# A change to a kernel

A Trainium2 kernel in raw Bass for eight cores. Each change is traced through the code before it is run; then its result is given, and at the end why.

## The inputs

From the reference program:

~~~python
kernel_name = 'mk_recurrent_d1_jaxref_1024_8ab2b6'
def setup_inputs(seed: int = 0):
    np.random.seed(seed)
    _w = jnp.asarray
    def _L0_attn_setup():
        import jax, jax.numpy as jnp
        import numpy as np
        D_MODEL = 1024
        NUM_HEADS = 16
        D_K = D_MODEL // NUM_HEADS
        ROPE_THETA = 10000.0
        def _apply_rope(t):
            S, dk = (t.shape[-2], t.shape[-1])
            inv_freq = 1.0 / ROPE_THETA ** (jnp.arange(0, dk, 2) / dk)
            angles = jnp.outer(jnp.arange(S), inv_freq)
            cos = jnp.repeat(jnp.cos(angles), 2, axis=-1).astype(t.dtype)
            sin = jnp.repeat(jnp.sin(angles), 2, axis=-1).astype(t.dtype)
            t_even = t[..., 0::2]
            t_odd = t[..., 1::2]
            t_rot = jnp.stack([-t_odd, t_even], axis=-1).reshape(t.shape)
            return t * cos + t_rot * sin
        key = jax.random.key(seed)
        kx, kq, kk, kv, ko = jax.random.split(key, 5)
        B, S = (4, 2048)
        std = (2.0 / (D_MODEL + D_MODEL)) ** 0.5
        def w(k):
            return jax.random.truncated_normal(k, -3.0, 3.0, (D_MODEL, D_MODEL), jnp.float32) * std
        return {'x': jax.random.normal(kx, (B, S, D_MODEL), jnp.float32), 'Wq': w(kq), 'Wk': w(kk), 'Wv': w(kv), 'Wo': w(ko)}
    _L0_attn_in = _L0_attn_setup()
    def _L0_ffn_setup():
        import jax, jax.numpy as jnp
        import numpy as np
        B, S, H, F, G = (8, 2048, 1024, 4096, 128)
        EPS = 1e-05
        def _dequant(q, scales, g):
            K, N = q.shape
            w = (q.astype(jnp.float32) - 128.0).reshape(K // g, g, N) * scales[:, None, :]
            return w.reshape(K, N)
        key = jax.random.key(seed)
        ks = jax.random.split(key, 8)
        x = jax.random.normal(ks[0], (B, S, H), dtype=jnp.float32)
        ln_gamma = jnp.ones((H,), jnp.float32)
        ln_beta = jnp.zeros((H,), jnp.float32)
        fc1_q = jax.random.randint(ks[1], (H, F), 0, 256, dtype=jnp.int32)
        fc2_q = jax.random.randint(ks[2], (F, H), 0, 256, dtype=jnp.int32)
        fc1_scales = jax.random.uniform(ks[3], (H // G, F), jnp.float32) * 0.02 + 0.001
        fc2_scales = jax.random.uniform(ks[4], (F // G, H), jnp.float32) * 0.02 + 0.001
        fc1_bias = jax.random.normal(ks[5], (F,), jnp.float32) * 0.02
        fc2_bias = jax.random.normal(ks[6], (H,), jnp.float32) * 0.02
        return {'x': x, 'ln_gamma': ln_gamma, 'ln_beta': ln_beta, 'fc1_q': fc1_q, 'fc1_scales': fc1_scales, 'fc1_bias': fc1_bias, 'fc2_q': fc2_q, 'fc2_scales': fc2_scales, 'fc2_bias': fc2_bias}
    _L0_ffn_in = _L0_ffn_setup()
    _d = {
        "L0_attn_x": _L0_attn_in["x"],
        "L0_attn_Wq": _L0_attn_in["Wq"],
        "L0_attn_Wk": _L0_attn_in["Wk"],
        "L0_attn_Wv": _L0_attn_in["Wv"],
        "L0_attn_Wo": _L0_attn_in["Wo"],
        "L0_ffn_ln_gamma": _L0_ffn_in["ln_gamma"],
        "L0_ffn_ln_beta": _L0_ffn_in["ln_beta"],
        "L0_ffn_fc1_q": _L0_ffn_in["fc1_q"],
        "L0_ffn_fc1_scales": _L0_ffn_in["fc1_scales"],
        "L0_ffn_fc1_bias": _L0_ffn_in["fc1_bias"],
        "L0_ffn_fc2_q": _L0_ffn_in["fc2_q"],
        "L0_ffn_fc2_scales": _L0_ffn_in["fc2_scales"],
        "L0_ffn_fc2_bias": _L0_ffn_in["fc2_bias"],
    }
    _x0 = _d["L0_attn_x"]
    _d["L0_attn_x"] = jax.random.normal(jax.random.fold_in(jax.random.key(seed), 1), (8, 2048, 1024), dtype=_x0.dtype)
    del _x0
    return _d
~~~

## The kernel

This version passes the check below. Parts that the changes do not touch are left out, as marked.

~~~python
import numpy as np
import ml_dtypes
from contextlib import ExitStack
import concourse.bass as bass
import concourse.mybir as mybir
from concourse.bass_utils import run_bass_kernel_spmd
F32 = mybir.dt.float32
BF16 = mybir.dt.bfloat16
I32 = mybir.dt.int32
AF = mybir.ActivationFunctionType
ALU = mybir.AluOpType
AX = mybir.AxisListType
S = 2048
D = 1024
H = 16
DK = 64
F = 4096
NT = S // 128
NCH = D // 128
NFC = F // 128
NP = H // 2
EPS = 1e-5
LN8 = float(np.log(0.125))
BASE = 16896
TOP = 229344
class Eng:
    def __init__(self, sem):
        self.sem = sem
        self.n = 0
        self.items = []
        self.seen = {}
    def do(self, fn):
        self.items.append(fn)
    def tick(self, fn):
        self.n += 1
        self.items.append(lambda e: fn(e).then_inc(self.sem, 1))
        return (self.sem, self.n)
    def wait(self, *toks):
        for tok in toks:
            if tok is None:
                continue
            sem, v = tok
            if self.seen.get(sem.num, 0) >= v:
                continue
            self.seen[sem.num] = v
            self.items.append(lambda e, sem=sem, v=v: e.wait_ge(sem, v))
    def dma(self, slot, out, in_):
        slot.n += 16
        self.items.append(lambda e: e.dma_start(out=out, in_=in_).then_inc(slot.sem, 16))
        return (slot.sem, slot.n)
class Slot:
    def __init__(self, sem):
        self.sem = sem
        self.n = 0
def fap(t, dims, offset=0):
    return bass.AP(t, offset, [[t.shape[1], 128]] + [list(d) for d in dims])
def build_nc():
    nc = bass.Bass("TRN2", target_bir_lowering=False)
    nc.sbuf_base = TOP
    x_d = nc.dram_tensor("x", [S, D], F32, kind="ExternalInput")
    wq_d = nc.dram_tensor("wq", [NP * 128, D], F32, kind="ExternalInput")
    wk_d = nc.dram_tensor("wk", [NP * 128, D], F32, kind="ExternalInput")
    wv_d = nc.dram_tensor("wv", [D, D], F32, kind="ExternalInput")
    wo_d = nc.dram_tensor("wo", [D, D], F32, kind="ExternalInput")
    gam_d = nc.dram_tensor("ln_gamma", [128, NCH], F32, kind="ExternalInput")
    bet_d = nc.dram_tensor("ln_beta", [128, NCH], F32, kind="ExternalInput")
    q1_d = nc.dram_tensor("fc1_q", [NFC * 128, D], I32, kind="ExternalInput")
    s1_d = nc.dram_tensor("fc1_scales", [NFC, D], F32, kind="ExternalInput")
    b1_d = nc.dram_tensor("fc1_bias", [128, NFC], F32, kind="ExternalInput")
    q2_d = nc.dram_tensor("fc2_q", [F, D], I32, kind="ExternalInput")
    s2_d = nc.dram_tensor("fc2_scales", [NFC, D], F32, kind="ExternalInput")
    b2_d = nc.dram_tensor("fc2_bias", [D], F32, kind="ExternalInput")
    ths_d = nc.dram_tensor("ths", [128, S], F32, kind="ExternalInput")
    thc_d = nc.dram_tensor("thc", [128, S], F32, kind="ExternalInput")
    idn_d = nc.dram_tensor("ident", [128, 128], F32, kind="ExternalInput")
    msk_d = nc.dram_tensor("cmask", [128, 128], F32, kind="ExternalInput")
    out_d = nc.dram_tensor("out", [S, D], F32, kind="ExternalOutput")
    y_d = nc.dram_tensor("y_spill", [8 * 128, NFC * 256], BF16, kind="Internal")
    w1_d = nc.dram_tensor("w1_deq", [NFC * 128, D], BF16, kind="Internal")
    w2_d = nc.dram_tensor("w2_deq", [F, D], BF16, kind="Internal")
    g2_d = nc.dram_tensor("g2_row", [16, 128], F32, kind="Internal")
    def at(name, cols, dt, off):
        return nc.alloc_sbuf_tensor_at(name, [128, cols], dt, offset=off).ap().tensor
    pos = [BASE]
    def const(name, cols, dt, size):
        off = pos[0]
        pos[0] += (cols * size + 31) // 32 * 32
        return at(name, cols, dt, off)
# ... lines 89 to 93 left out
    idn_f = const("idn_f", 128, F32, 4)
    msk = const("msk", 128, BF16, 2)
    ones64 = const("ones64", 64, BF16, 2)
    hsel = const("hsel", 32, BF16, 2)
    ones_row = const("ones_row", 128, BF16, 2)
# ... lines 99 to 106 left out
    ln8 = const("ln8", 1, F32, 4)
    nm = const("nm", 2, F32, 4)
    nm2 = const("nm2", 4, F32, 4)
    stb = const("stb", 2, BF16, 2)
    negub = const("negub", NP, F32, 4)
    def region(size):
        off = pos[0]
        pos[0] += size
        assert pos[0] <= TOP, pos[0]
        return off
    RA, RB, RC = region(32768), region(32768), region(32768)
    RD = region(16384)
    RE = region(20480)
    RF = region(12288)
    RG = region(18432)
    RH = region(8192)
    RI = region(8192)
    RK = region(20480)
    xn = at("xn", NCH * S, BF16, RA)
    v_tm = at("v_tm", NT * D, BF16, RB)
    o_fm = at("o_fm", NP * S, BF16, RC)
    qb = [[at(f"qk{i}{j}", S, BF16, RD + 8192 * i + 4096 * j) for j in range(2)] for i in range(2)]
    raw = [at(f"raw{j}", S, BF16, RE + 4096 * j) for j in range(2)]
    swp = [at(f"swp{j}", S, BF16, RE + 8192 + 4096 * j) for j in range(2)]
    sq = at("sq", S, BF16, RE + 16384)
# ... lines 132 to 134 left out
    cos_t = at("cos_t", S, BF16, RI)
    sin_t = at("sin_t", S, BF16, RI + 4096)
# ... lines 137 to 143 left out
    xnb = [at(f"xnb{i}", D, BF16, RK + 16384 + 2048 * i) for i in range(2)]
    wv = [at(f"wv{p}", NCH * 256, BF16, RC + 4096 * (4 + p)) for p in range(4)]
    ths = at("ths_sb", S, F32, RG)
    thc = at("thc_sb", S, F32, RG + 8192)
    g2_rep = at("g2_rep", S, BF16, RI)
    w2a = at("w2a", 16 * D, BF16, RB)
    w2b = at("w2b", 16 * D, BF16, RD)
    w1t = [at(f"w1t{i}", D, BF16, RH + 2048 * i) for i in range(4)]
# ... lines 152 to 157 left out
    with ExitStack() as es:
        def sem(name):
            return es.enter_context(nc.semaphore(name))
        PE, VE, SC, GP, SP = (Eng(sem(n)) for n in ("cPE", "cVE", "cSC", "cGP", "cSP"))
        def slot(name):
            return Slot(sem(name))
        ps = [es.enter_context(nc.psum_tensor(f"ps{i}", [128, 1024], F32)) for i in range(4)]
        fb = [ps[3][:, 0:512], ps[3][:, 512:1024]]
        sl_c, sl_cp, sl_cm = slot("sC"), slot("sCP"), slot("sCM")
        sl_x = [slot(f"sX{i}") for i in range(8)]
        sl_s0 = [slot(f"sS0{i}") for i in range(4)]
        sl_th = slot("sTH")
        sl_wv = [slot(f"sWV{i}") for i in range(4)]
        sl_w = [slot(f"sW{i}") for i in range(2)]
        sl_sw = [slot(f"sSW{i}") for i in range(2)]
        sl_dl = [slot(f"sDL{i}") for i in range(3)]
# ... lines 174 to 184 left out
        heavy = [False]
        def later(n, fn):
            put_off.append((now[0] + n, fn))
        def step():
            now[0] += 1
            heavy[0] = False
            due = [p for p in put_off if p[0] <= now[0]]
            for p in due:
                put_off.remove(p)
            for p in due:
                p[1]()
# ... lines 196 to 203 left out
        t_eps = GP.tick(lambda e: e.memset(eps[:], EPS))
        GP.wait(t_eps)
        GP.do(lambda e: e.memset(hsel[0:64, 0:1], 1.0))
        t_gp0 = GP.tick(lambda e: e.memset(hsel[64:128, 1:2], 1.0))
        def load_wqk(m, wait=None):
            GP.wait(wait)
            GP.dma(sl_w[m % 2], wqk[m % 2][0][:], wq_d[128 * m:128 * (m + 1), :])
            return GP.dma(sl_w[m % 2], wqk[m % 2][1][:], wk_d[128 * m:128 * (m + 1), :])
# ... lines 212 to 214 left out
        def load_x(t):
            if t >= 8:
                SP.wait(t_xn[t - 8])
            t_x[t] = SP.dma(sl_x[t % 8], xbuf[t % 8][:], x_d[128 * t:128 * (t + 1), :])
# ... lines 219 to 231 left out
        def norm(t):
            xb, xo = xbuf[t % 8], xnb[t % 2]
            VE.wait(t_r1[t])
            tok = VE.tick(lambda e: e.tensor_scalar(
                nb[:, t:t + 1], mv[:, 2 * t:2 * t + 1], r1[:, t:t + 1], -1.0, ALU.mult, ALU.mult))
            SC.wait(tok, t_T.get(t - 2))
            t_xn[t] = SC.tick(lambda e: e.activation(
                xo[:], xb[:], AF.Identity, bias=nb[:, t:t + 1], scale=r1[:, t:t + 1]))
        def transp(t):
            xo = xnb[t % 2]
            pt = fb[t % 2].bitcast(BF16)
            PE.wait(t_xn[t], t_idn, t_ev.get(t - 2))
            for fc in range(NCH):
                fn = (lambda fc: lambda e: e.transpose(
                    pt[:, 128 * fc:128 * (fc + 1)], xo[:, 128 * fc:128 * (fc + 1)], idn[:]))(fc)
                if fc < NCH - 1:
                    PE.do(fn)
                else:
                    t_T[t] = PE.tick(fn)
        def to_xn(t):
            pt = fb[t % 2].bitcast(BF16)
            SC.wait(t_T[t])
            t_ev[t] = SC.tick(lambda e: e.activation(
                fap(xn, [[S, NCH], [1, 128]], offset=128 * t),
                pt.rearrange("p (a b) -> p a b", b=128), AF.Copy))
        f_free = {0: None, 1: None}
        f_next = [0]
        t_raw, t_sq, t_nq, t_swap, t_rope = {}, {}, {}, {}, {}
        t_sqf = [None]
        t_last_s = {}
        t_unit = {}
        t_wv, t_v, t_vmm = {}, {}, {}
        t_nm, t_neg, t_row, t_stb, t_trn = {}, {}, {}, {}, {}
        def take_bank():
            b = f_next[0] % 2
            f_next[0] += 1
            PE.wait(f_free[b])
            return b
        def side_bank():
            b = f_next[0] % 2
            PE.wait(f_free[b])
            return b
        def unit(m, j, tg, bank=None, free=None):
            state = {}
            def one(fc):
                if fc == 0:
                    if bank is None:
                        state["b"] = take_bank()
                        state["p"] = fb[state["b"]]
                    else:
                        PE.wait(free)
                        state["p"] = bank
                    PE.wait(t_wqk[m], t_ev[4 * tg + 3])
                p = state["p"]
                w = wqk[m % 2][j]
                fn = (lambda e: e.matmul(p, w[:, 128 * fc:128 * (fc + 1)],
                                         xn[:, S * fc + 512 * tg:S * fc + 512 * (tg + 1)],
                                         start=(fc == 0), stop=(fc == NCH - 1)))
                if fc < NCH - 1:
                    PE.do(fn)
                    return
                tok = PE.tick(fn)
                t_unit[(m, j, tg)] = tok
                VE.wait(tok, t_rope.get((m - 1, j)))
                t_raw[(m, j, tg)] = VE.tick(lambda e: e.tensor_copy(raw[j][:, 512 * tg:512 * (tg + 1)], p))
                if bank is None:
                    f_free[state["b"]] = t_raw[(m, j, tg)]
                if tg == 3:
                    swap(m, j)
                    square(m, j)
                    later(3 if m == 1 else 5, lambda: rope(m, j))
                    if j == 1 and m + 2 < NP:
                        t_wqk[m + 2] = load_wqk(m + 2, tok)
            return [(1.0, (lambda fc: lambda: one(fc))(fc)) for fc in range(NCH)]
        def load_wv(p):
            t_wv[p] = GP.dma(sl_wv[p], fap(wv[p], [[256, NCH], [1, 256]]),
                             bass.AP(wv_d, 256 * p, [[D, 128], [128 * D, NCH], [1, 256]]))
        def v_unit(p, t2, bank=None, free=None, put=None):
            state = {}
            def one(u, fc):
                t = 2 * t2 + u
                if (u, fc) == (0, 0):
                    if bank is None:
                        state["b"] = take_bank()
                        state["p"] = fb[state["b"]]
                    else:
                        PE.wait(free)
                        state["p"] = bank
                    PE.wait(t_wv[p], t_ev[2 * t2 + 1])
                z = state["p"]
                fn = (lambda e: e.matmul(
                    z[:, 256 * u:256 * (u + 1)], xn[:, S * fc + 128 * t:S * fc + 128 * (t + 1)],
                    wv[p][:, 256 * fc:256 * (fc + 1)], start=(fc == 0), stop=(fc == NCH - 1)))
                if (u, fc) != (1, NCH - 1):
                    PE.do(fn)
                    return
                tok = PE.tick(fn)
                t_vmm[p] = tok
                def out():
                    VE.wait(tok)
                    t_v[(p, t2)] = VE.tick(lambda e: e.tensor_copy(
                        fap(v_tm, [[D, 2], [1, 256]], offset=2 * D * t2 + 256 * p),
                        z.rearrange("p (a b) -> p a b", b=256)))
                    if bank is None:
                        f_free[state["b"]] = t_v[(p, t2)]
                if put is None:
                    out()
                else:
                    put(out)
            return [(0.5, (lambda u, fc: lambda: one(u, fc))(u, fc)) for u in range(2) for fc in range(NCH)]
        def swap(m, j):
            SP.wait(t_raw[(m, j, 3)], t_rope.get((m - 1, j)))
            for a, b in ((0, 32), (32, 0), (64, 96), (96, 64)):
                t_swap[(m, j)] = SP.dma(sl_sw[j], swp[j][a:a + 32, :], raw[j][b:b + 32, :])
        def square(m, j):
            VE.wait(t_raw[(m, j, 3)], t_sqf[0])
            t_sq[(m, j)] = VE.tick(lambda e: e.tensor_mul(sq[:], raw[j][:], raw[j][:]))
        def norm_mm(m, j):
            b = side_bank()
            src = sqb if (m, j) == (0, 1) else sq
            PE.wait(t_sq[(m, j)], t_gp0)
            for tg in range(4):
                fn = (lambda tg: lambda e: e.matmul(
                    ps[3][32 * tg:32 * (tg + 1), 512 * b:512 * (b + 1)], hsel[:],
                    src[:, 512 * tg:512 * (tg + 1)], start=True, stop=True,
                    tile_position=(0, 32 * tg), skip_group_check=True))(tg)
                if tg < 3:
                    PE.do(fn)
                else:
                    tok = PE.tick(fn)
            if src is sq:
                t_sqf[0] = tok
            VE.wait(tok)
            if j == 0:
                VE.wait(t_trn.get(m - 1))
            t_nm[(m, j)] = VE.tick(lambda e: e.reduce_max(nm[:, j:j + 1], fb[b], axis=AX.X))
            f_free[b] = t_nm[(m, j)]
        def bound_rows(m):
            b = side_bank()
            PE.wait(t_nm[(m, 0)], t_nm[(m, 1)], t_c)
            PE.do(lambda e: e.transpose(ps[3][0:1, 512 * b:512 * b + 128], nm[:, 0:1], idn_f[:]))
            tok = PE.tick(lambda e: e.transpose(ps[3][0:1, 512 * b + 128:512 * b + 256], nm[:, 1:2], idn_f[:]))
            t_trn[m] = tok
            VE.wait(tok)
            tok = VE.tick(lambda e: e.reduce_max(
                nm2[0:1, 0:2], ps[3][0:1, 512 * b:512 * b + 256].rearrange("p (a b) -> p a b", b=128), axis=AX.X))
            f_free[b] = tok
            VE.wait(tok)
            tok = VE.tick(lambda e: e.tensor_scalar(
                nm2[0:1, 2:3], nm2[0:1, 0:1], nm2[0:1, 1:2], 1e-18, ALU.mult, ALU.max))
            SC.wait(tok, t_gp0)
            tok = SC.tick(lambda e: e.activation(nm2[0:1, 3:4], nm2[0:1, 2:3], AF.Ln))
            SC.wait(tok)
            tok = SC.tick(lambda e: e.activation(nm2[0:1, 2:3], nm2[0:1, 3:4], AF.Exp, scale=0.5,
                                                 bias=ln8[0:1, 0:1]))
            VE.wait(tok)
            t_stb[m] = VE.tick(lambda e: e.tensor_scalar(
                stb[0:1, 0:1], nm2[0:1, 2:3], 1.0, -1.0, ALU.add, ALU.mult))
        def bound_bc(m):
            b = side_bank()
            PE.wait(t_stb[m])
            tok = PE.tick(lambda e: e.matmul(fb[b][:, 0:1], ones_row[0:1, :], stb[0:1, 0:1], start=True, stop=True))
            VE.wait(tok)
            t_neg[m] = VE.tick(lambda e: e.tensor_copy(negub[:, m:m + 1], fb[b][:, 0:1]))
            f_free[b] = t_neg[m]
        def rope(m, j):
            def by_sin():
                heavy[0] = True
                VE.wait(t_swap[(m, j)], t_cos)
                VE.do(lambda e: e.tensor_mul(swp[j][:], swp[j][:], sin_t[:]))
            def by_cos():
                heavy[0] = True
                tok = VE.tick(lambda e: e.tensor_mul(raw[j][:], raw[j][:], cos_t[:]))
                later(max(1, 1 + 20 * (m - 1) - now[0]), lambda: add(tok))
            def add(tok):
                heavy[0] = True
                VE.wait(tok, t_last_s.get(m - 2))
                t_rope[(m, j)] = VE.tick(lambda e: e.tensor_add(qb[m % 2][j][:], raw[j][:], swp[j][:]))
            by_sin()
            later(1, by_cos)
        load_wv(0)
        for t in range(1, 8):
            load_x(t)
        load_c = [(idn_f, idn_d[:]), (gam, gam_d[:]), (bet, bet_d[:]), (b1, b1_d[:]),
# ... lines 416 to 419 left out
        def qk0(j, tg):
            p = ps[2][:, 512 * j:512 * (j + 1)]
            PE.wait(t_wqk[0], t_ev[4 * tg + 3], t_raw.get((0, j, tg - 1)))
            for fc in range(NCH):
                fn = (lambda fc: lambda e: e.matmul(
                    p, wqk[0][j][:, 128 * fc:128 * (fc + 1)], xn[:, S * fc + 512 * tg:S * fc + 512 * (tg + 1)],
                    start=(fc == 0), stop=(fc == NCH - 1)))(fc)
                if fc < NCH - 1:
                    PE.do(fn)
                else:
                    tok = PE.tick(fn)
            t_unit[(0, j, tg)] = tok
        def raw0(j, tg):
            VE.wait(t_unit[(0, j, tg)])
            t_raw[(0, j, tg)] = VE.tick(lambda e: e.tensor_copy(
                raw[j][:, 512 * tg:512 * (tg + 1)], ps[2][:, 512 * j:512 * (j + 1)]))
            SP.wait(t_raw[(0, j, tg)])
            for a, b in ((0, 32), (32, 0), (64, 96), (96, 64)):
                t_s0[tg] = SP.dma(sl_s0[tg], swp[j][a:a + 32, 512 * tg:512 * (tg + 1)],
                                  raw[j][b:b + 32, 512 * tg:512 * (tg + 1)])
        t_rope0 = {}
        def square0(tg):
            lo, hi = 512 * tg, 512 * (tg + 1)
            for j in range(2):
                dst = (sq, sqb)[j]
                VE.wait(t_raw[(0, j, tg)])
                t_sq[(0, j)] = VE.tick((lambda j, dst: lambda e: e.tensor_mul(
                    dst[:, lo:hi], raw[j][:, lo:hi], raw[j][:, lo:hi]))(j, dst))
        def rope0(tg):
            lo, hi = 512 * tg, 512 * (tg + 1)
            VE.wait(t_s0[tg], t_cos)
            toks = []
            for j in range(2):
                VE.do((lambda j: lambda e: e.tensor_mul(swp[j][:, lo:hi], swp[j][:, lo:hi], sin_t[:, lo:hi]))(j))
                toks.append(VE.tick((lambda j: lambda e: e.tensor_mul(
                    raw[j][:, lo:hi], raw[j][:, lo:hi], cos_t[:, lo:hi]))(j)))
            for j in range(2):
                VE.wait(toks[j])
                t_rope[(0, j)] = VE.tick((lambda j: lambda e: e.tensor_add(
                    qb[0][j][:, lo:hi], raw[j][:, lo:hi], swp[j][:, lo:hi]))(j))
            t_rope0[tg] = t_rope[(0, 1)]
        def v0(t2, put):
            for _, fn in v_unit(0, t2, bank=ps[t2 % 2][:, 0:512], free=t_v.get((0, t2 - 2)), put=put):
                fn()
        for t in range(NT + 2):
# ... lines 465 to 476 left out
            if t == 12:
                GP.wait(t_x[12])
                load_wv(1)
                t_wqk[1] = load_wqk(1)
# ... lines 481 to 512 left out
        def g2_chain():
            VE.wait(t_c, t_r1[NT - 1])
            tok = VE.tick(lambda e: e.tensor_mul(g2t[:], r1[:], r1[:]))
            VE.wait(tok)
            tok = VE.tick(lambda e: e.tensor_mul(g2t[:], g2t[:], fap(mv, [[2, NT]], offset=1)))
            SC.wait(tok)
            tok = SC.tick(lambda e: e.activation(lnv[:], g2t[:], AF.Ln, bias=eps[:, 0:1]))
            SC.wait(tok)
            tok = SC.tick(lambda e: e.activation(g2t[:], lnv[:], AF.Exp, scale=-0.5))
            t_g2t[0] = tok
            VE.do(lambda e: e.tensor_scalar_mul(b2h[:], b2h[:], 0.5))
        def g2_row():
            b = side_bank()
            PE.wait(t_g2t[0], t_c)
            tok = PE.tick(lambda e: e.transpose(ps[3][0:16, 512 * b:512 * b + 128], g2t[:, 0:16], idn_f[:]))
            VE.wait(tok)
            tok = VE.tick(lambda e: e.tensor_copy(g2b[0:16, :], ps[3][0:16, 512 * b:512 * b + 128]))
            f_free[b] = tok
            SP.wait(tok)
            t_row[0] = SP.dma(sl_g, g2_d[:], g2b[0:16, :])
        g2_chain()
        order = [("v", 1, range(0, 4)), ("q", 1, None), ("q", 2, None), ("v", 1, range(4, 8)), ("q", 3, None), ("q", 4, None),
                 ("v", 2, range(8)), ("q", 5, None), ("q", 6, None), ("v", 3, range(8)), ("q", 7, None)]
        extra = [(0.0, (1.0, lambda: norm_mm(0, 0))), (4.0, (1.0, lambda: norm_mm(0, 1))),
                 (9.0, (0.2, lambda: bound_rows(0))), (20.0, (0.1, lambda: bound_bc(0))),
                 (44.0, (0.1, lambda: g2_row()))]
        units = []
        at_pos = 0.0
        for what, m, part in order:
            if what == "q":
                extra.append((at_pos + 38, (1.0, (lambda m: lambda: norm_mm(m, 0))(m))))
                extra.append((at_pos + 70, (1.0, (lambda m: lambda: norm_mm(m, 1))(m))))
                extra.append((at_pos + 76, (0.2, (lambda m: lambda: bound_rows(m))(m))))
                extra.append((at_pos + 84, (0.1, (lambda m: lambda: bound_bc(m))(m))))
                for j in range(2):
                    for tg in range(4):
                        units += unit(m, j, tg)
            else:
                for t2 in part:
                    units += v_unit(m, t2)
            at_pos += 64 if what == "q" else 8 * len(part)
        fill = []
        at_pos = 0.0
        while units or extra:
            if extra and (extra[0][0] <= at_pos or not units):
# ... lines 558 to 566 left out
        def fill_to(target):
            while fill and filled[0] + 0.5 * fill[0][0] <= target:
                cost, fn = fill.pop(0)
                filled[0] += cost
                fn()
# ... lines 572 to 575 left out
        n_att = 48
        t_dl, t_dv, t_ds = {}, {}, {}
        on_set = {}
        t_free0 = [t_xn[NT - 1], t_T[NT - 1], t_T[NT - 2], t_cos]
        def dq_set(k):
            return k % 3 if k < n_att else k % 2
        def dq_load(k):
            w, c = jobs[k]
            qd, sd = ((q1_d, s1_d), (q2_d, s2_d))[w]
            i = dq_set(k)
            if i in on_set:
                SP.wait(t_dv[on_set[i]])
            else:
                SP.wait(*t_free0)
            on_set[i] = k
            SP.dma(sl_dl[i], dqi[i][:], qd[128 * c:128 * (c + 1), :])
            t_dl[k] = SP.dma(sl_dl[i], dqs[i][:], bass.AP(sd, c * D, [[0, 128], [1, D]]))
        t_dso = {}
        def dq_do(k, dst=None):
            i = dq_set(k)
            out = dqo[i][:] if dst is None else dst
            VE.wait(t_dl[k], *t_free0)
            if dst is None:
                VE.wait(t_dso.get(i))
            t_dv[k] = VE.tick(lambda e: e.scalar_tensor_tensor(
                out, dqi[i][:], -128.0, dqs[i][:], ALU.add, ALU.mult))
        def dq_store(k):
            w, c = jobs[k]
            i = dq_set(k)
            SP.wait(t_dv[k])
            t_ds[k] = SP.dma(sl_ds[i], (w1_d, w2_d)[w][128 * c:128 * (c + 1), :], dqo[i][:])
            t_dso[i] = t_ds[k]
        def dq_next(k):
            dq_do(k)
            def after():
                dq_store(k)
                if k + 3 < n_att:
                    dq_load(k + 3)
            later(1, after)
        t_s, t_p, t_pfree = {}, {}, {}
        t_bank = [None, None]
        at_next = []
        t_o = {}
# ... lines 619 to 621 left out
        def scores(m, qg, kt):
# ... lines 623 to 626 left out
            qa, ka = qb[m % 2]
            if m == 0:
                PE.wait(t_rope0[qg])
            else:
                PE.wait(t_rope[(m, 0)], t_rope[(m, 1)])
            PE.wait(t_exp_bank[half])
            if m == 0 and kt < 2:
# ... lines 634 to 646 left out
        def probs(m, qg, kt, tok):
# ... lines 648 to 652 left out
            used[0] += 1
            slot_of[(m, qg, kt)] = u
            p = pbuf[u]
            SC.wait(tok, t_neg[m], t_pfree.get(u))
            tok = SC.tick(lambda e: e.activation(
                fap(p, [[512, 2], [1, n]], offset=off), fap(z, [[512, 2], [1, n]], offset=off),
                AF.Exp, bias=negub[:, m:m + 1], scale=0.125))
            t_exp_bank[half] = tok
            t_p[(m, qg, kt)] = tok
        def mask(m, qg, kt):
            off = 128 * (kt - 4 * qg)
            p = pbuf[slot_of[(m, qg, kt)]]
            VE.wait(t_p[(m, qg, kt)], t_msk)
            t_p[(m, qg, kt)] = VE.tick(lambda e: e.tensor_mul(
                fap(p, [[512, 2], [1, 128]], offset=off), fap(p, [[512, 2], [1, 128]], offset=off),
                fap(msk, [[0, 2], [1, 128]])))
        def values(m, qg, c):
            K = 4 * qg + 4
            PE.wait(t_v[(m // 2, c)])
            for what in range(2):
                for kt in (2 * c, 2 * c + 1):
                    off = max(0, 128 * (kt - 4 * qg))
                    p = pbuf[slot_of[(m, qg, kt)]]
                    PE.wait(t_p[(m, qg, kt)])
                    if kt == 0:
                        PE.wait(t_bank[what])
                    for jj in range(2):
                        at_v = 1024 * kt + 64 * (2 * m + jj)
                        w = v_tm[:, at_v:at_v + 64] if what == 0 else ones64[:]
                        fn = (lambda what, jj, kt, p, off, w: lambda e: e.matmul(
                            ps[2][64 * jj:64 * (jj + 1), 512 * what + off:512 * (what + 1)], w,
                            p[:, 512 * jj + off:512 * (jj + 1)], start=(kt == 0), stop=(kt == K - 1),
                            tile_position=(0, 64 * jj), skip_group_check=True))(what, jj, kt, p, off, w)
                        if (what, kt, jj) == (1, 2 * c + 1, 1):
                            tok = PE.tick(fn)
                        else:
                            PE.do(fn)
            for kt in (2 * c, 2 * c + 1):
                t_pfree[slot_of[(m, qg, kt)]] = tok
            if 2 * c + 2 == K:
                group_end(m, qg, tok)
        def group_end(m, qg, tok):
            g = 4 * m + qg
            i = g % 2
            SC.wait(tok, t_o.get(g - 2))
            t_bank[1] = SC.tick(lambda e: e.activation(linv[i][:], ps[2][:, 512:1024], AF.Ln))
            SC.wait(t_bank[1])
            t_li = SC.tick(lambda e: e.activation(linv[i][:], linv[i][:], AF.Exp, scale=-1.0))
            def scale():
                VE.wait(t_li)
                VE.wait(t_xn[NT - 1])
                if m >= 4:
                    VE.wait(t_vmm[m - 4])
                t_o[g] = VE.tick(lambda e: e.tensor_mul(
                    o_fm[:, S * m + 512 * qg:S * m + 512 * (qg + 1)], ps[2][:, 0:512], linv[i][:]))
                t_bank[0] = t_o[g]
            at_next.append(scale)
        kinds = []
        for m in range(NP):
            for qg in range(4):
                for c in range(2 * qg + 2):
                    w = 1.8 if c == 2 * qg + 1 else 3.0 if c == 2 * qg else 3.2
                    kinds.append((m, qg, c, w + (5.5 if c == 0 else 0.5 if c == 1 else 0.0)))
        last_fill = 20 * (NP - 1) - 7
        weight = sum(k[3] for k in kinds[:last_fill])
        t_h = {}
        t_g2 = [None]
        def load_g2():
            GP.wait(t_row[0], t_rope[(NP - 1, 1)])
            t_g2[0] = GP.dma(sl_gr, g2_rep[:], bass.AP(g2_d, 0, [[0, 128], [1, S]]))
        def make_h(fc):
            VE.wait(t_g2[0], t_c, t_unit[(NP - 1, 1, 3)])
            tok = VE.tick(lambda e: e.tensor_mul(xn[:, S * fc:S * (fc + 1)], xn[:, S * fc:S * (fc + 1)], g2_rep[:]))
            VE.wait(tok)
            t_h[fc] = VE.tick(lambda e: e.tensor_scalar(
                xn[:, S * fc:S * (fc + 1)], xn[:, S * fc:S * (fc + 1)], gam[:, fc:fc + 1], bet[:, fc:fc + 1],
                ALU.mult, ALU.add))
        t_w1, t_c1 = {}, {}
        def load_w1(f):
            if f < 4:
                SP.wait(t_unit[(NP - 1, 1, 3)])
            else:
                SP.wait(t_c1[f - 4])
            if f < 3:
                SP.wait(t_ds[NFC - 1], t_ds[NFC - 2], t_ds[NFC - 3])
            t_w1[f] = SP.dma(sl_w1[f % 4], w1t[f % 4][:], w1_d[128 * f:128 * (f + 1), :])
        done = 0
        run = 0.0
        prev = None
        ns = len(kinds)
        for s, (m, qg, c, w) in enumerate(kinds):
            step()
            if s == 1:
                rope0(3)
                for k in range(3):
                    dq_load(k)
            if s in (3, 5, 7):
                GP.wait(t_last_s[0])
                if s == 3:
                    t_wqk[2] = load_wqk(2, t_unit[(0, 1, 3)])
                else:
                    load_wv(2 if s == 5 else 3)
            for fn in at_next:
                fn()
            at_next.clear()
            if prev and prev[2] >= 2 * prev[1]:
                for kt in (2 * prev[2], 2 * prev[2] + 1):
                    mask(prev[0], prev[1], kt)
            if s > 3 and done < n_att and (n_att * (s + 1)) // (ns - 8) > done and (
                    not heavy[0] or (n_att * (s + 1)) // (ns - 8) > done + 1):
                dq_next(done)
                done += 1
# ... lines 765 to 774 left out
            if c > 0:
                values(*prev)
            prev = (m, qg, c)
            if s == ns - 20:
                load_g2()
            if ns - 18 <= s < ns - 2 and (s - ns + 18) % 2 == 0:
                make_h((s - ns + 18) // 2)
            if s == ns - 4:
                for f in range(3):
                    load_w1(f)
        step()
        for kt in (2 * prev[2], 2 * prev[2] + 1):
            mask(prev[0], prev[1], kt)
        values(*prev)
        for fn in at_next:
# ... lines 790 to 798 left out
        t_s_free, t_z_free, t_o_out, t_fin, t_xt, t_sd = {}, {}, {}, {}, {}, {}
        def load_y(g):
            i = g % 3
            if g == 0:
                SP.wait(t_dv[len(jobs) - 1], t_ys[NFC - 4])
                t_y[g] = SP.dma(sl_y[i], ybuf[i][:, 0:256 * (NFC - 3)], y_d[0:128, 0:256 * (NFC - 3)])
                return
            if g < 3:
                SP.wait(t_c1[NFC - 1])
            else:
                SP.wait(t_z[2 * (g - 3) + 1])
            SP.wait(t_ys[NFC - 1], t_ys[NFC - 2], t_ys[NFC - 3])
            t_y[g] = SP.dma(sl_y[i], ybuf[i][:], y_d[128 * g:128 * (g + 1), :])
# ... lines 812 to 817 left out
        for f in range(NFC):
            if f + 3 < NFC:
                load_w1(f + 3)
            if f == 0:
                GP.wait(t_o[31], t_ds[n_att - 1], t_ds[n_att - 2], t_ds[n_att - 3])
                SP.wait(t_att, t_ds[n_att - 1], t_ds[n_att - 2], t_ds[n_att - 3])
                VE.wait(t_att)
                for k in range(n_att, n_att + 2):
                    dq_load(k)
            if 18 <= f < 26:
                GP.wait(t_c1[f - 2])
                t_wo = GP.dma(sl_wo, wo[:, 1024 * (f - 18):1024 * (f - 17)], wo_d[128 * (f - 18):128 * (f - 17), :])
            if f < 16:
# ... lines 831 to 837 left out
            for tg in range(4):
# ... lines 839 to 844 left out
                for fc in range(NCH):
                    if f == 0 and tg == 0:
                        PE.wait(t_h[fc])
                    fn = (lambda k, fc, f, tg: lambda e: e.matmul(
                        ring[k], w1t[f % 4][:, 128 * fc:128 * (fc + 1)],
# ... lines 850 to 853 left out
                    else:
                        tok = PE.tick(fn)
                SC.wait(tok, t_ys.get(f - 3), t_c)
                if f < 3:
                    SC.wait(t_att)
# ... lines 859 to 864 left out
            t_ys[f] = SP.dma(sl_ys[f % 3], bass.AP(y_d, 256 * f, [[NFC * 256, 128], [128 * NFC * 256, 8], [1, 256]]),
                             fap(yst[f % 3], [[256, 8], [1, 256]]))
        def load_xt(t):
            SP.wait(t_fin.get(t - 2), t_h[NCH - 1])
            t_xt[t] = SP.dma(sl_xt[t % 2], xt[t % 2][:], x_d[128 * t:128 * (t + 1), :])
        def out_proj(t):
            z = ps[2 - 2 * (t % 2)]
            PE.wait(t_wo, t_o[31], t_s_free.get(t - 2), t_bank[0], t_bank[1], t_ring[2], t_ring[3], t_ring[0], t_ring[1])
            for hf in range(2):
                for fc in range(NCH):
                    fn = (lambda hf, fc: lambda e: e.matmul(
                        z[:, 512 * hf:512 * (hf + 1)], o_fm[:, S * fc + 128 * t:S * fc + 128 * (t + 1)],
                        wo[:, 1024 * fc + 512 * hf:1024 * fc + 512 * (hf + 1)],
                        start=(fc == 0), stop=(fc == NCH - 1)))(hf, fc)
                    if (hf, fc) == (1, NCH - 1):
                        t_sd[t] = PE.tick(fn)
                    else:
                        PE.do(fn)
        def fc2(t):
            g, i = t // 2, (t // 2) % 3
            z = ps[3 - 2 * (t % 2)]
            sp = ps[2 - 2 * (t % 2)]
            PE.wait(t_y[g], t_w2, t_dv[len(jobs) - 1], t_z_free.get(t - 2), f_free[0], f_free[1])
            u = t % 2
            xx, ff = xt[u], tf[u]
            VE.wait(t_xt[t], t_o_out.get(t - 2), t_c1[NFC - 1])
            tok = VE.tick(lambda e: e.tensor_scalar(ff[:], xx[:], mv[:, 2 * t:2 * t + 1], r1[:, t:t + 1],
                                                    ALU.subtract, ALU.mult))
# ... lines 893 to 948 left out
_CONST_CACHE = {}
def _constants():
# ... lines 951 to 955 left out
    def wrap(a):
        a = (a + np.pi) % (2 * np.pi) - np.pi
        return np.clip(a, -3.1415925, 3.1415925).astype(np.float32)
    s = wrap(ang)
    _CONST_CACHE.update(
        ths=np.concatenate([-s, s, -s, s], axis=0),
        thc=np.tile(wrap(ang + np.pi / 2), (4, 1)),
# ... lines 963 to 972 left out
    def pairs(w):
        w = np.asarray(w, np.float32)[:, c["wperm"]].reshape(NCH, 128, NP, 128)
        return np.ascontiguousarray(w.transpose(2, 1, 0, 3).reshape(NP * 128, D))
# ... lines 976 to 997 left out
~~~

## The check

Each version is built for the chip and then run in the instruction-level simulator with its race detector on. The run must end, and the outputs must be finite and agree with the reference within bounds. A version can fail by a data race, a semaphore race, a deadlock, NaN or inf, wrong values, a read of memory that it has not written, or a refusal by the build. The simulator fills memory that was never written with NaN and refuses most reads of bytes that still belong to an earlier tile.

## Change 1, to the kernel above

~~~diff
--- before.py
+++ after.py
@@ -109,6 +109,9 @@
     nm2 = const("nm2", 4, F32, 4)
     stb = const("stb", 2, BF16, 2)
     negub = const("negub", NP, F32, 4)
+    nm7 = const("nm7", 4, F32, 4)
+    run7 = const("run7", 4, F32, 4)
+    negub7 = const("negub7", 4, F32, 4)
     def region(size):
         off = pos[0]
         pos[0] += size
@@ -145,7 +148,7 @@
     wv = [at(f"wv{p}", NCH * 256, BF16, RC + 4096 * (4 + p)) for p in range(4)]
     ths = at("ths_sb", S, F32, RG)
     thc = at("thc_sb", S, F32, RG + 8192)
-    g2_rep = at("g2_rep", S, BF16, RI)
+    g2_rep = at("g2_rep", S, BF16, RG + 14336)
     w2a = at("w2a", 16 * D, BF16, RB)
     w2b = at("w2b", 16 * D, BF16, RD)
     w1t = [at(f"w1t{i}", D, BF16, RH + 2048 * i) for i in range(4)]
@@ -166,6 +169,7 @@
         sl_c, sl_cp, sl_cm = slot("sC"), slot("sCP"), slot("sCM")
         sl_x = [slot(f"sX{i}") for i in range(8)]
         sl_s0 = [slot(f"sS0{i}") for i in range(4)]
+        sl_s7 = [slot(f"sS7{i}") for i in range(4)]
         sl_th = slot("sTH")
         sl_wv = [slot(f"sWV{i}") for i in range(4)]
         sl_w = [slot(f"sW{i}") for i in range(2)]
@@ -284,11 +288,14 @@
                     PE.wait(t_wqk[m], t_ev[4 * tg + 3])
                 p = state["p"]
                 w = wqk[m % 2][j]
-                fn = (lambda e: e.matmul(p, w[:, 128 * fc:128 * (fc + 1)],
-                                         xn[:, S * fc + 512 * tg:S * fc + 512 * (tg + 1)],
-                                         start=(fc == 0), stop=(fc == NCH - 1)))
+                for r in (0, 64):
+                    fn = (lambda r: lambda e: e.matmul(
+                        p[r:r + 64, :], w[:, 128 * fc + r:128 * fc + r + 64],
+                        xn[:, S * fc + 512 * tg:S * fc + 512 * (tg + 1)], start=(fc == 0), stop=(fc == NCH - 1),
+                        tile_position=(0, r), skip_group_check=True))(r)
+                    if (fc, r) != (NCH - 1, 64):
+                        PE.do(fn)
                 if fc < NCH - 1:
-                    PE.do(fn)
                     return
                 tok = PE.tick(fn)
                 t_unit[(m, j, tg)] = tok
@@ -296,10 +303,12 @@
                 t_raw[(m, j, tg)] = VE.tick(lambda e: e.tensor_copy(raw[j][:, 512 * tg:512 * (tg + 1)], p))
                 if bank is None:
                     f_free[state["b"]] = t_raw[(m, j, tg)]
-                if tg == 3:
+                if m == NP - 1:
+                    quarter7(j, tg)
+                elif tg == 3:
                     swap(m, j)
                     square(m, j)
-                    later(3 if m == 1 else 5, lambda: rope(m, j))
+                    later(2 if m == 1 else 3 if m >= 5 else 5, lambda: rope(m, j))
                     if j == 1 and m + 2 < NP:
                         t_wqk[m + 2] = load_wqk(m + 2, tok)
             return [(1.0, (lambda fc: lambda: one(fc))(fc)) for fc in range(NCH)]
@@ -319,11 +328,14 @@
                         state["p"] = bank
                     PE.wait(t_wv[p], t_ev[2 * t2 + 1])
                 z = state["p"]
-                fn = (lambda e: e.matmul(
-                    z[:, 256 * u:256 * (u + 1)], xn[:, S * fc + 128 * t:S * fc + 128 * (t + 1)],
-                    wv[p][:, 256 * fc:256 * (fc + 1)], start=(fc == 0), stop=(fc == NCH - 1)))
+                for r in (0, 64):
+                    fn = (lambda r: lambda e: e.matmul(
+                        z[r:r + 64, 256 * u:256 * (u + 1)], xn[:, S * fc + 128 * t + r:S * fc + 128 * t + r + 64],
+                        wv[p][:, 256 * fc:256 * (fc + 1)], start=(fc == 0), stop=(fc == NCH - 1),
+                        tile_position=(0, r), skip_group_check=True))(r)
+                    if (u, fc, r) != (1, NCH - 1, 64):
+                        PE.do(fn)
                 if (u, fc) != (1, NCH - 1):
-                    PE.do(fn)
                     return
                 tok = PE.tick(fn)
                 t_vmm[p] = tok
@@ -409,6 +421,77 @@
                 t_rope[(m, j)] = VE.tick(lambda e: e.tensor_add(qb[m % 2][j][:], raw[j][:], swp[j][:]))
             by_sin()
             later(1, by_cos)
+        t_s7, t_sq7, t_rope7, t_neg7, t_nm7, t_stb7 = {}, {}, {}, {}, {}, {}
+        def quarter7(j, tg):
+            lo, hi = 512 * tg, 512 * (tg + 1)
+            SP.wait(t_raw[(NP - 1, j, tg)], t_rope[(NP - 2, j)])
+            for a, b in ((0, 32), (32, 0), (64, 96), (96, 64)):
+                t_s7[tg] = SP.dma(sl_s7[tg], swp[j][a:a + 32, lo:hi], raw[j][b:b + 32, lo:hi])
+            VE.wait(t_sqf[0], t_raw[(NP - 1, j, tg)])
+            t_sq7[(tg, j)] = VE.tick(lambda e: e.tensor_mul(
+                sq[:, 512 * j:512 * (j + 1)], raw[j][:, lo:hi], raw[j][:, lo:hi]))
+            if j == 1:
+                later(3, lambda: products7(tg))
+        def products7(tg):
+            heavy[0] = True
+            lo, hi = 512 * tg, 512 * (tg + 1)
+            VE.wait(t_s7[tg], t_last_s[NP - 3])
+            toks = []
+            for j in range(2):
+                VE.do((lambda j: lambda e: e.tensor_mul(swp[j][:, lo:hi], swp[j][:, lo:hi], sin_t[:, lo:hi]))(j))
+                toks.append(VE.tick((lambda j: lambda e: e.tensor_mul(
+                    raw[j][:, lo:hi], raw[j][:, lo:hi], cos_t[:, lo:hi]))(j)))
+            for j in range(2):
+                VE.wait(toks[j])
+                t_rope7[tg] = VE.tick((lambda j: lambda e: e.tensor_add(
+                    qb[(NP - 1) % 2][j][:, lo:hi], raw[j][:, lo:hi], swp[j][:, lo:hi]))(j))
+            t_rope[(NP - 1, 1)] = t_rope7[tg]
+        def norm7(tg):
+            b = side_bank()
+            PE.wait(t_sq7[(tg, 0)], t_sq7[(tg, 1)])
+            for j in range(2):
+                fn = (lambda j: lambda e: e.matmul(
+                    ps[3][32 * j:32 * (j + 1), 512 * b:512 * (b + 1)], hsel[:], sq[:, 512 * j:512 * (j + 1)],
+                    start=True, stop=True, tile_position=(0, 32 * j), skip_group_check=True))(j)
+                if j == 0:
+                    PE.do(fn)
+                else:
+                    t_sqf[0] = PE.tick(fn)
+            VE.wait(t_sqf[0])
+            t_nm7[tg] = VE.tick(lambda e: e.reduce_max(nm7[0:64, tg:tg + 1], ps[3][0:64, 512 * b:512 * (b + 1)],
+                                                       axis=AX.X))
+            f_free[b] = t_nm7[tg]
+        def rows7(tg):
+            b = side_bank()
+            PE.wait(t_nm7[tg])
+            tok = PE.tick(lambda e: e.transpose(ps[3][0:1, 512 * b:512 * b + 64], nm7[0:64, tg:tg + 1],
+                                                idn_f[0:64, 0:64]))
+            VE.wait(tok)
+            new = run7[0:1, 0:2] if tg == 0 else run7[0:1, 2:4]
+            tok = VE.tick(lambda e: e.reduce_max(
+                new, ps[3][0:1, 512 * b:512 * b + 64].rearrange("p (a b) -> p a b", b=32), axis=AX.X))
+            f_free[b] = tok
+            VE.wait(tok)
+            if tg > 0:
+                tok = VE.tick(lambda e: e.tensor_max(run7[0:1, 0:2], run7[0:1, 0:2], run7[0:1, 2:4]))
+                VE.wait(tok)
+            tok = VE.tick(lambda e: e.tensor_scalar(
+                nm2[0:1, 2:3], run7[0:1, 0:1], run7[0:1, 1:2], 1e-18, ALU.mult, ALU.max))
+            SC.wait(tok)
+            tok = SC.tick(lambda e: e.activation(nm2[0:1, 3:4], nm2[0:1, 2:3], AF.Ln))
+            SC.wait(tok)
+            tok = SC.tick(lambda e: e.activation(nm2[0:1, 2:3], nm2[0:1, 3:4], AF.Exp, scale=0.5,
+                                                 bias=ln8[0:1, 0:1]))
+            VE.wait(tok)
+            t_stb7[tg] = VE.tick(lambda e: e.tensor_scalar(
+                stb[0:1, 0:1], nm2[0:1, 2:3], 1.0, -1.0, ALU.add, ALU.mult))
+        def bc7(tg):
+            b = side_bank()
+            PE.wait(t_stb7[tg])
+            tok = PE.tick(lambda e: e.matmul(fb[b][:, 0:1], ones_row[0:1, :], stb[0:1, 0:1], start=True, stop=True))
+            VE.wait(tok)
+            t_neg7[tg] = VE.tick(lambda e: e.tensor_copy(negub7[:, tg:tg + 1], fb[b][:, 0:1]))
+            f_free[b] = t_neg7[tg]
         load_wv(0)
         for t in range(1, 8):
             load_x(t)
@@ -531,8 +614,11 @@
             SP.wait(tok)
             t_row[0] = SP.dma(sl_g, g2_d[:], g2b[0:16, :])
         g2_chain()
-        order = [("v", 1, range(0, 4)), ("q", 1, None), ("q", 2, None), ("v", 1, range(4, 8)), ("q", 3, None), ("q", 4, None),
-                 ("v", 2, range(8)), ("q", 5, None), ("q", 6, None), ("v", 3, range(8)), ("q", 7, None)]
+        order = [("v", 1, range(0, 4)), ("q", 1, None), ("q", 2, None), ("v", 1, range(4, 6)),
+                 ("q", 3, None), ("v", 1, range(6, 8)), ("q", 4, None), ("v", 2, range(0, 6)),
+                 ("q", 5, None), ("v", 2, range(6, 8)), ("q", 6, None),
+                 ("v", 3, range(0, 6)), ("t", 0, None), ("t", 1, None),
+                 ("v", 3, range(6, 8)), ("t", 2, None), ("t", 3, None)]
         extra = [(0.0, (1.0, lambda: norm_mm(0, 0))), (4.0, (1.0, lambda: norm_mm(0, 1))),
                  (9.0, (0.2, lambda: bound_rows(0))), (20.0, (0.1, lambda: bound_bc(0))),
                  (44.0, (0.1, lambda: g2_row()))]
@@ -540,17 +626,26 @@
         at_pos = 0.0
         for what, m, part in order:
             if what == "q":
-                extra.append((at_pos + 38, (1.0, (lambda m: lambda: norm_mm(m, 0))(m))))
+                extra.append((at_pos + 42, (1.0, (lambda m: lambda: norm_mm(m, 0))(m))))
                 extra.append((at_pos + 70, (1.0, (lambda m: lambda: norm_mm(m, 1))(m))))
                 extra.append((at_pos + 76, (0.2, (lambda m: lambda: bound_rows(m))(m))))
                 extra.append((at_pos + 84, (0.1, (lambda m: lambda: bound_bc(m))(m))))
                 for j in range(2):
                     for tg in range(4):
                         units += unit(m, j, tg)
+                at_pos += 64
+            elif what == "t":
+                extra.append((at_pos + 22, (0.5, (lambda m: lambda: norm7(m))(m))))
+                extra.append((at_pos + 27, (0.1, (lambda m: lambda: rows7(m))(m))))
+                extra.append((at_pos + 34, (0.1, (lambda m: lambda: bc7(m))(m))))
+                for j in range(2):
+                    units += unit(NP - 1, j, m)
+                at_pos += 16
             else:
                 for t2 in part:
                     units += v_unit(m, t2)
-            at_pos += 64 if what == "q" else 8 * len(part)
+                at_pos += 8 * len(part)
+        extra.sort(key=lambda x: x[0])
         fill = []
         at_pos = 0.0
         while units or extra:
@@ -627,6 +722,8 @@
             qa, ka = qb[m % 2]
             if m == 0:
                 PE.wait(t_rope0[qg])
+            elif m == NP - 1:
+                PE.wait(t_rope7[qg])
             else:
                 PE.wait(t_rope[(m, 0)], t_rope[(m, 1)])
             PE.wait(t_exp_bank[half])
@@ -653,10 +750,11 @@
             used[0] += 1
             slot_of[(m, qg, kt)] = u
             p = pbuf[u]
-            SC.wait(tok, t_neg[m], t_pfree.get(u))
+            bias = negub7[:, qg:qg + 1] if m == NP - 1 else negub[:, m:m + 1]
+            SC.wait(tok, t_neg7[qg] if m == NP - 1 else t_neg[m], t_pfree.get(u))
             tok = SC.tick(lambda e: e.activation(
                 fap(p, [[512, 2], [1, n]], offset=off), fap(z, [[512, 2], [1, n]], offset=off),
-                AF.Exp, bias=negub[:, m:m + 1], scale=0.125))
+                AF.Exp, bias=bias, scale=0.125))
             t_exp_bank[half] = tok
             t_p[(m, qg, kt)] = tok
         def mask(m, qg, kt):
@@ -712,13 +810,14 @@
             for qg in range(4):
                 for c in range(2 * qg + 2):
                     w = 1.8 if c == 2 * qg + 1 else 3.0 if c == 2 * qg else 3.2
-                    kinds.append((m, qg, c, w + (5.5 if c == 0 else 0.5 if c == 1 else 0.0)))
-        last_fill = 20 * (NP - 1) - 7
+                    w += 5.5 if c == 0 else 0.5 if c == 1 else 0.0
+                    kinds.append((m, qg, c, 1.15 * w if m == 0 else w))
+        last_fill = 144
         weight = sum(k[3] for k in kinds[:last_fill])
         t_h = {}
         t_g2 = [None]
         def load_g2():
-            GP.wait(t_row[0], t_rope[(NP - 1, 1)])
+            GP.wait(t_row[0])
             t_g2[0] = GP.dma(sl_gr, g2_rep[:], bass.AP(g2_d, 0, [[0, 128], [1, S]]))
         def make_h(fc):
             VE.wait(t_g2[0], t_c, t_unit[(NP - 1, 1, 3)])
@@ -741,6 +840,12 @@
         prev = None
         ns = len(kinds)
         for s, (m, qg, c, w) in enumerate(kinds):
+            if prev and prev[2] >= 2 * prev[1]:
+                for kt in (2 * prev[2], 2 * prev[2] + 1):
+                    mask(prev[0], prev[1], kt)
+            for fn in at_next:
+                fn()
+            at_next.clear()
             step()
             if s == 1:
                 rope0(3)
@@ -752,12 +857,6 @@
                     t_wqk[2] = load_wqk(2, t_unit[(0, 1, 3)])
                 else:
                     load_wv(2 if s == 5 else 3)
-            for fn in at_next:
-                fn()
-            at_next.clear()
-            if prev and prev[2] >= 2 * prev[1]:
-                for kt in (2 * prev[2], 2 * prev[2] + 1):
-                    mask(prev[0], prev[1], kt)
             if s > 3 and done < n_att and (n_att * (s + 1)) // (ns - 8) > done and (
                     not heavy[0] or (n_att * (s + 1)) // (ns - 8) > done + 1):
                 dq_next(done)
@@ -775,10 +874,10 @@
             if c > 0:
                 values(*prev)
             prev = (m, qg, c)
-            if s == ns - 20:
+            if s == 100:
                 load_g2()
-            if ns - 18 <= s < ns - 2 and (s - ns + 18) % 2 == 0:
-                make_h((s - ns + 18) // 2)
+            if ns - 12 <= s < ns - 4:
+                make_h(s - ns + 12)
             if s == ns - 4:
                 for f in range(3):
                     load_w1(f)
@@ -819,7 +918,7 @@
             if f + 3 < NFC:
                 load_w1(f + 3)
             if f == 0:
-                GP.wait(t_o[31], t_ds[n_att - 1], t_ds[n_att - 2], t_ds[n_att - 3])
+                GP.wait(t_o[31], t_ds[n_att - 1], t_ds[n_att - 2], t_ds[n_att - 3], t_h[NCH - 1])
                 SP.wait(t_att, t_ds[n_att - 1], t_ds[n_att - 2], t_ds[n_att - 3])
                 VE.wait(t_att)
                 for k in range(n_att, n_att + 2):
@@ -865,7 +964,7 @@
             t_ys[f] = SP.dma(sl_ys[f % 3], bass.AP(y_d, 256 * f, [[NFC * 256, 128], [128 * NFC * 256, 8], [1, 256]]),
                              fap(yst[f % 3], [[256, 8], [1, 256]]))
         def load_xt(t):
-            SP.wait(t_fin.get(t - 2), t_h[NCH - 1])
+            SP.wait(t_fin.get(t - 2), t_h[NCH - 1], t_rope7[3])
             t_xt[t] = SP.dma(sl_xt[t % 2], xt[t % 2][:], x_d[128 * t:128 * (t + 1), :])
         def out_proj(t):
             z = ps[2 - 2 * (t % 2)]
~~~

### Trace

1. Hunks in order.
- Consts `nm7`, `run7`, `negub7`, 32 bytes each per partition.
- `g2_rep` moves from `RI` to `RG + 14336`, 4096 bytes.
- Four semaphores `sl_s7`.
- `unit` and `v_unit` split each matmul into two 64-column tiles at `(0, r)`.
- For m = 7, `quarter7` replaces `swap`/`square`/`rope`. Rope delays change.
- New `quarter7`, `products7`, `norm7`, `rows7`, `bc7`.
- New `order`, extra positions, sort.
- `scores`/`probs` use `t_rope7[qg]`, `t_neg7[qg]`.
- `kinds` weights, `last_fill = 144`, `load_g2` drops a wait.
- Mask and `at_next` move ahead of `step()`.
- `load_g2` at s = 100, `make_h` at s = 148..155.
- GP gains `t_h[7]` at f = 0; `load_xt` gains `t_rope7[3]`.

2. Space. Growth is 96 bytes. The listed regions sum to 202752; with `BASE` that is 219648, leaving 9696 for constants. The constants are partly left out, so the total cannot be formed.

3. Split matmuls. Does the second `start=True` destroy the first half? Output partitions are 0..63 and 64..127 of one bank. The Trainium skill's PSUM page says a first matmul clears bits only over the quadrants it writes, so the halves are independent. In `v_unit`, u = 1 starts after u = 0 has finished its eight accumulations, so its clear loses no sum. Stationary slices are `[128, 64]`, outputs `[64, 512]` or `[64, 256]`, inside one bank. The tick is on (fc 7, r 64); the tensor engine page states matmuls complete in program order, so the copy's wait covers both halves.

4. `quarter7` on `raw` and `swp`. The copy waits `t_rope.get((6, j))`, and a missing token would drop the wait. With fill roughly spread over run weight (606.6 for 144 steps, 659 units of fill), unit(6,1,3) lands near s = 114; rope comes at +3, cos +1, add +1, near 119. unit(7,0,0) finishes at position 568, near s = 126. The token exists, and `quarter7` indexes it directly, so absence would be an error and not a race. Each `sl_s7[tg]` receives eight DMAs, 128 in all; `products7(tg)` waits for 128, the full total.

5. `sq` reuse. `quarter7(0, tg+1)` writes `sq[:, 0:512]`; has `norm7(tg)` been issued? norm7(0) sits at t0+22, the overwrite at t0+24. norm7(1) is at t1+22, with t2 at t1+32. norm7(2) is at t2+22, unit(7,0,3) ends at t2+24. `VE.wait(t_sqf[0], ...)` then covers each. For tg = 0 the last reader is norm_mm(6,1), at q6+70, while t0 starts at q6+112. For ordinary m, norm_mm(m,0) at +42 is still before square(m,1) at +64. This assumes extras do not advance `at_pos` in the omitted loop; the `at_pos += 64` bookkeeping counts units only.

6. `norm7`. `hsel` has 32 columns, giving partitions 0..31 for q and 32..63 for k, in the bank `side_bank` returns, which the current unit does not occupy. `reduce_max` reads those 64 partitions. The transpose takes `nm7[0:64, tg]` with a 64×64 identity, and a view of two groups of 32 gives the q and k maxima. Every written `nm7` byte precedes its read.

7. `rows7`/`bc7`. For tg = 0 run7[0:2] is written first; later trips write 2:4, wait, max, wait. `nm2` is rewritten only after VE waited on the previous Exp. `stb` is rewritten after bc7(tg-1): positions +34 against +43, and VE waited on its matmul. tg = 3 comes after the units end, in sorted order.

8. Is the bias valid? Group qg reads k tiles up to 4qg+3, that is quarters 0..qg. The running maximum covers them, so the bound holds. One bias serves all exps of a query group, so numerator and denominator agree.

9. `products7` writes `qb[1]` quarters. The last reader before is m = 5, covered by `t_last_s[NP - 3]`. Issue times: tg 0 near s = 131, tg 1 near 135, tg 2 near 143, tg 3 near 146. Needs are s = 140, 142, 146, 152. The biases likewise: bc7(1) near 137, bc7(2) and bc7(3) near 143.

10. Pacing for other heads. rope(5,1): unit(5,1,3) near s = 94, add near 99, need 100. rope(1,1): the old code needed its unit done by s = 15, implying a prefill of at least about 17; with it the new rate reaches position 99.4 by s = 16, and 2+1+1 gives 20. bound_bc(5) falls near s = 99..100, tight. The lines around `fill_to` are left out, and this cannot be closed exactly.

11. Values tokens. v(1,6..7) near s = 53, needed near s = 59. v(3,6..7) near s = 137, and `scale` for (7,0), which reads `t_vmm[3]`, is traced at s = 142. So `o_fm` over `wv[3]` is protected.

12. Moved mask and scale. Could a cycle form? Each wait names a token already produced while tracing, so every wait points backwards in generation order and no cycle is possible. `t_bank[0]` is still set before the next group's values: `at_next` runs at the head of the following step. The mask still precedes `values(*prev)`.

13. `g2_rep`. `cos_t`/`sin_t` are read until about s = 146; an early load into `RI` would have clobbered `cos_t`, but the new address does not. Who owns `RG + 14336`? `thc` reaches RG+16384 but is dead after `t_cos`. Other RG owners are in omitted lines. RG's 18432 bytes would fit a dequant set (10240) plus `linv` (4096), leaving exactly 4096, perhaps once `sqb`, whose last reader precedes g2_row on PE and so `t_row[0]`. The added `t_h[NCH - 1]` at GP before the `wo` load matches `wo` overlapping this range. This is inference, not proof.

14. `make_h` at 148..155 waits `t_unit[(7,1,3)]`, the final `xn` reader on PE: v(3,6..7) comes before it in `order`. `load_xt` now waits on `t_rope7[3]`, the token of the add behind the last cos/sin readers, which suits a buffer in `RI`.

15. Weighing. No printed line yields a fault. The riskiest new access is the early `g2_rep` load at s = 100 into RG; its visible guards are `GP.wait(t_row[0])` and the later `t_h[NCH - 1]` wait, with the RG layout partly unseen. Next is the tight issue of bound_bc(5). The forecast is that the version passes.

Verdict before the run: it passes the check (chance of passing: 82 in 100).

### Result

The version passed the check. It also gave the right result on a Trainium2 chip.

## Why change 1 passed

A near version failed with a data race:

~~~text
RaceCondition: Single-core race (core 0)
READ(raw0_76) without proper synchronization with prior op WRITE(raw0_76) which is DVE instruction #439, but this READ is only synchronized with DVE instructions through #437.
Prior Instruction I-2950 : DVE TensorCopy out=[dt.bfloat16@raw0_76_set:[[2048, 128], [1, 512]]] in=[dt.float32@ps3_set:[[1024, 128], [1, 512]]]  update:S[cVE]++1
Current Instruction I-2951 : DVE TensorTensor out=[dt.bfloat16@sq_80_set:[[2048, 128], [1, 512]]] in=[dt.bfloat16@raw0_76_set:[[2048, 128], [1, 512]], dt.bfloat16@raw0_76_set:[[2048, 128], [1, 512]]] op=AluOpType.mult  update:S[cVE]++1
~~~

From that version to this one:

~~~diff
--- before.py
+++ after.py
@@ -428,5 +428,5 @@
             for a, b in ((0, 32), (32, 0), (64, 96), (96, 64)):
                 t_s7[tg] = SP.dma(sl_s7[tg], swp[j][a:a + 32, lo:hi], raw[j][b:b + 32, lo:hi])
-            VE.wait(t_sqf[0])
+            VE.wait(t_sqf[0], t_raw[(NP - 1, j, tg)])
             t_sq7[(tg, j)] = VE.tick(lambda e: e.tensor_mul(
                 sq[:, 512 * j:512 * (j + 1)], raw[j][:, lo:hi], raw[j][:, lo:hi]))
~~~

The easiest break is the new square in `quarter7`. `unit` emits the VE `tensor_copy` into `raw[j][:, lo:hi]`, and for m = `NP - 1` calls `quarter7(j, tg)` at once. That issues `e.tensor_mul(sq[:, 512 * j:512 * (j + 1)], raw[j][:, lo:hi], raw[j][:, lo:hi])` on VE. `SP.wait(t_raw[(NP - 1, j, tg)], ...)` holds only the queue that issues the swap DMAs.

The near version had `VE.wait(t_sqf[0])`, a token of the tensor engine. Its message names exactly this pair: I-2950, the copy from `ps3` into `raw0_76`, DVE instruction #439, and I-2951, the multiply into `sq_80`, ordered only through #437. This version's `VE.wait(t_sqf[0], t_raw[(NP - 1, j, tg)])` supplies the missing completion.

The deciding rule fits the message and the Trainium skill's Vector engine page: a later Vector instruction needs a wait or an explicit drain to read what the Vector instruction just before it wrote. That page measured stale reads of the just-written tail on trn2. The near version on a chip: not run.

The other hazards of the new code close too: `t_s7[tg]` stands at the full 128 of its slot, each reuse of `sq` follows the previous reading matmul (`norm_mm(6, 1)` first, then `norm7`) through `t_sqf[0]`, and `t_last_s[NP - 3]` guards `qb[1]`.

The trace in hindsight. The forecast was right, but no step decided the nearest risk. Step 5 wrote "`VE.wait(t_sqf[0], ...)`", eliding `t_raw[(NP - 1, j, tg)]`, and tested only the overwrite of `sq`. Step 4 treated `raw` for the copy and DMAs, not the square.

Step 15, "riskiest new access is the early `g2_rep` load": the near run puts an access open to a race in the copy and square of `quarter7`.

Step 11, "traced at s = 142": `scale` joins `at_next` after that step's printed head, so by the printed lines it runs at s = 143, with more margin.

Steps 4, 9, 10 and 11 use pacing from a partly unseen `fill_to`; step 13 guesses the RG layout. The pass settles those doubts for the simulator, and the chip gave the right result.

To carry over. When a change adds a Vector instruction that reads what the Vector instruction just before it wrote, check that the Vector queue itself waits on the writer's token; a wait on the DMA queue, or on the token of a tensor engine instruction issued without waiting for the writer, does not cover it.
